# A change to a kernel

A Trainium2 kernel in raw Bass. Each change is traced through the code before it is run; then its result is given, and at the end why.

## The inputs

From the reference program:

~~~python
kernel_name = 'mk_conv_seq_d1_conv_nchw512_aa349c'
_drawn_inputs = setup_inputs
def setup_inputs(seed: int = 0):
    np.random.seed(seed)
    _w = jnp.asarray
    def _rec_inputs():
        import jax
        import jax.numpy as jnp
        _gk = jax.random.key(seed)
        x = -0.000125 + 0.9999 * jax.random.normal(jax.random.fold_in(_gk, 1), (4, 512, 128, 128), jnp.float32)
        return x
    x = _rec_inputs()
    def _L0_conv_setup():
        import jax, jax.numpy as jnp
        import numpy as np
        DIM = 512
        NB = 8
        BS = DIM // NB
        MODES = (64, 33)
        LAM = 0.01
        B, H, W = (4, 128, 128)
        def _complex_linear(zr, zi, wr, wi, br, bi):
            yr = jnp.einsum('bhwni,nij->bhwnj', zr, wr) - jnp.einsum('bhwni,nij->bhwnj', zi, wi) + br
            yi = jnp.einsum('bhwni,nij->bhwnj', zr, wi) + jnp.einsum('bhwni,nij->bhwnj', zi, wr) + bi
            return (yr, yi)
        def _softshrink(y, lam):
            return jnp.sign(y) * jnp.maximum(jnp.abs(y) - lam, 0.0)
        key = jax.random.key(seed)
        ks = jax.random.split(key, 10)
        f32 = jnp.float32
        return {'x': jax.random.normal(ks[0], (B, DIM, H, W), dtype=f32), 'w1_real': jax.random.normal(ks[1], (NB, BS, BS), dtype=f32) * 0.02, 'w1_imag': jax.random.normal(ks[2], (NB, BS, BS), dtype=f32) * 0.02, 'b1_real': jax.random.normal(ks[3], (NB, BS), dtype=f32) * 0.02, 'b1_imag': jax.random.normal(ks[4], (NB, BS), dtype=f32) * 0.02, 'w2_real': jax.random.normal(ks[5], (NB, BS, BS), dtype=f32) * 0.02, 'w2_imag': jax.random.normal(ks[6], (NB, BS, BS), dtype=f32) * 0.02, 'b2_real': jax.random.normal(ks[7], (NB, BS), dtype=f32) * 0.02, 'b2_imag': jax.random.normal(ks[8], (NB, BS), dtype=f32) * 0.02, 'fuse_w': jax.random.normal(ks[9], (DIM, DIM), dtype=f32) * 0.02}
    _L0_conv_all = _L0_conv_setup()
    _L0_conv_in = {k: v for k, v in _L0_conv_all.items() if k in ('w1_real', 'w1_imag', 'b1_real', 'b1_imag', 'w2_real', 'w2_imag', 'b2_real', 'b2_imag', 'fuse_w', )}
    del _L0_conv_all
    return {
        "x": x,
        "L0_conv_w1_real": _L0_conv_in["w1_real"],
        "L0_conv_w1_imag": _L0_conv_in["w1_imag"],
        "L0_conv_b1_real": _L0_conv_in["b1_real"],
        "L0_conv_b1_imag": _L0_conv_in["b1_imag"],
        "L0_conv_w2_real": _L0_conv_in["w2_real"],
        "L0_conv_w2_imag": _L0_conv_in["w2_imag"],
        "L0_conv_b2_real": _L0_conv_in["b2_real"],
        "L0_conv_b2_imag": _L0_conv_in["b2_imag"],
        "L0_conv_fuse_w": _L0_conv_in["fuse_w"],
    }
def setup_inputs(seed=0):
    import zlib
    import numpy as np
    out = dict(_drawn_inputs(seed))
    spreads = {}
    factors = {'L0_conv_w1_real': 8.0,
     'L0_conv_w1_imag': 8.0,
     'L0_conv_b1_real': 8.0,
     'L0_conv_b1_imag': 8.0,
     'L0_conv_w2_real': 8.0,
     'L0_conv_w2_imag': 8.0,
     'L0_conv_b2_real': 8.0,
     'L0_conv_b2_imag': 8.0}
    for name, (base, spread) in spreads.items():
        noise = np.random.default_rng([zlib.crc32(name.encode()), seed]).standard_normal(out[name].shape)
        drawn = base * np.exp(spread * noise) if base else spread * noise
        out[name] = jnp.asarray(drawn.astype(out[name].dtype))
    for name, factor in factors.items():
        out[name] = (out[name] * factor).astype(out[name].dtype)
    return out
~~~

## The kernel

This version passes the check below.

~~~python
import concourse.bass as bass
from concourse import mybir
from contextlib import ExitStack
B, C, H, W = 4, 512, 128, 128
NB, BS = 8, 64
KH, KW = 64, 33
LAM = 0.01
P = 128
CB = C // P
R2 = 2 * KW
SN = 96
NCONST = R2 + 6 * P
XB = 4
XH = 8
XE = 8
X_JOBS = H // XH
S1_JOBS = P // 8
S2_JOBS = (KW + 7) // 8
LN = 352
L_JOBS = KH * KW // LN
T_JOBS = 5
I1_KW = 3
I1_JOBS = KW // I1_KW
EG = [(0, 4), (4, 8), (8, 10), (10, 11)]
TH = 4
TP = TH * W
TILES = H // TH
UN = 4
X_LIST = [("x", j) for j in range(X_JOBS)]
def forward_list(with_next_x):
    xs = iter(X_LIST)
    def some_x(n):
        return [next(xs) for _ in range(n)] if with_next_x else []
    jobs = [("s1", j) for j in range(S1_JOBS)]
    jobs += some_x(1)
    for j in range(S2_JOBS):
        jobs += [("s2", j)] + some_x(1 if j == 0 else 2 if j < 4 else 0)
    layers = [("l1", 0)]
    for j in range(1, L_JOBS):
        layers += [("l1", j), ("l2", j - 1)]
    layers.append(("l2", L_JOBS - 1))
    for n, job in enumerate(layers):
        jobs += [job] + some_x(1 if n % 3 == 1 else 0)
        if job == ("l1", L_JOBS - 1):
            jobs += [("t", 0), ("t", 1)]
    jobs += [("i1", 0), ("i1", 1), ("i1", 2), ("t", 2), ("t", 3), ("i1", 3), ("i1", 4), ("t", 4)]
    for j in range(5, I1_JOBS):
        jobs += some_x(1 if j < 9 else 0) + [("i1", j)]
    return jobs + [("none", 0)] * (-len(jobs) % 4)
MIDDLE, LAST = forward_list(True), forward_list(False)
BEFORE = [[job for job in MIDDLE[n::4] if job[0] != "none"][-1] for n in range(4)]
assert all(stage in ("i1", "x") for stage, _ in BEFORE)
N_MIDDLE = sum(stage != "none" for stage, _ in MIDDLE)
N_IMAGE = X_JOBS + (CB - 1) * N_MIDDLE + sum(stage != "none" for stage, _ in LAST)
assert sum(job[0] == "x" for job in MIDDLE) == X_JOBS and N_IMAGE == CB * N_MIDDLE
def spectral_mix(nc, x, mlp, bias, fuse_t, const, out, spill):
    fp32 = mybir.dt.float32
    fp32r = mybir.dt.float32r
    ALU = mybir.AluOpType
    ACT = mybir.ActivationFunctionType
    x_rows = x.rearrange("b (k c) h w -> (b k) c h w", c=P)
    x_pix = x.rearrange("b (k c) h w -> b c k (h w)", c=P)
    out_pix = out.rearrange("b (k c) h w -> b c k (h w)", c=P)
    spill_r = spill.rearrange("b h m c -> b m h c")
    with ExitStack() as ctx:
        def sb(name, shape, dt=fp32):
            return ctx.enter_context(nc.sbuf_tensor(name, shape, dt))
        def sem(name):
            return ctx.enter_context(nc.semaphore(name))
        cst = sb("cst", [P, NCONST])
        f_w = cst[:, 0:SN]
        f_hr, f_hi, g_hr, g_hi, g_w, ident = [cst[:, R2 + P * n:R2 + P * (n + 1)] for n in range(6)]
        g_w = g_w[0:R2, :]
        fuse_hi = sb("fuse_hi", [P, CB, C], fp32r)
        fuse_lo = sb("fuse_lo", [P, CB, C], fp32r)
        mlp_w = sb("mlp_w", [P, 4, P])
        mlp_b = sb("mlp_b", [P, 4])
        zero = sb("zero", [P, 4, BS])
        xin = sb("xin", [P, XB, XH, W])
        big = sb("big", [P, P * P])
        xT = big[:, :].rearrange("p (h c) -> p h c", c=P)
        xt = big[:, 0:4 * CB * TP].rearrange("p (n k q) -> p n k q", n=4, k=CB)
        et = big[0:R2, 4 * CB * TP:6 * CB * TP].rearrange("p (n h c) -> p n h c", n=2, h=TH)
        ot = big[:, 6 * CB * TP:8 * CB * TP].rearrange("p (n k q) -> p n k q", n=2, k=CB)
        fuse_raw = big[:, 0:CB * C].rearrange("p (k o) -> p k o", k=CB)
        modes = sb("modes", [P, 2, KW * KH])
        modes_k = modes[:, :, :].rearrange("p g (m k) -> p g m k", k=KH)
        u = modes[:, :, :].rearrange("p g n -> p (g n)")[:, 0:2 * CB * TP].rearrange("p (n q) -> p n q", q=TP)
        hid = sb("hid", [P, 2, 2, LN])
        yt = sb("yt", [P, 2, 2, LN])
        clip = sb("clip", [P, 2, LN])
        ymz = sb("ymz", [P, 2, 2, LN])
        with nc.sbuf_tensor("fwd", [P, P * R2], fp32) as fwd:
            Bw = fwd[:, :].rearrange("p (c m) -> p c m", m=R2)
            V = fwd[:, 0:KW * P].rearrange("p (m c) -> p m c", c=P)
        u_hi = sb("u_hi", [P, 2, CB, TP], fp32r)
        u_lo = sb("u_lo", [P, 2, CB, TP], fp32r)
        sb("fwd_rest", [P, P * R2 - 4 * CB * TP])
        E = sb("E", [P, 2, KW, P])
        xearly = E[:, :, :, :].rearrange("p r m c -> p (r m c)")[:, 0:XE * XH * W].rearrange("p (n h w) -> p n h w", n=XE, h=XH)
        ps = ctx.enter_context(nc.psum_tensor("ps", [P, 8, 512], fp32))
        def bank(k, half):
            return ps[:, 2 * (k % 4) + half, :]
        def s1_out(k, half):
            return bank(k, half)[:, 0:4 * SN].rearrange("p (c m) -> p c m", m=SN)[:, :, 0:R2]
        def slot(k, p0):
            return ps[p0:p0 + 64, 2 * (k % 4):2 * (k % 4) + 2, :].rearrange("p a n -> p (a n)")
        fuse_in = sem("fuse_in")
        fuse_hi_ready, fuse_lo_ready = sem("fuse_hi_ready"), sem("fuse_lo_ready")
        zeroed = sem("zeroed")
        w_in, wneg_ready = sem("w_in"), sem("wneg_ready")
        xin_in = [sem(f"xin_in{n}") for n in range(XB)]
        xearly_in = [sem(f"xearly_in{n}") for n in range(XE)]
        job_done = sem("job_done")
        PER = {"x_act": X_JOBS, "x_dve": X_JOBS, "b_act": S1_JOBS, "b_dve": S1_JOBS, "z_act": S2_JOBS, "z_dve": S2_JOBS,
               "h_act": L_JOBS, "y_act": L_JOBS, "v_act": T_JOBS - 1, "v_dve": T_JOBS, "e_act": I1_JOBS, "e_dve": I1_JOBS}
        evac = {n: sem(n) for n in PER}
        CREDIT = {"e_act": I1_JOBS, "e_dve": I1_JOBS}
        clip_ready, ymz_ready, d_ready = sem("clip_ready"), sem("ymz_ready"), sem("d_ready")
        spilled = [sem(f"spilled{n}") for n in range(len(EG))]
        xt_in = [sem(f"xt_in{n}") for n in range(UN)]
        et_in = [sem(f"et_in{n}") for n in range(2)]
        et_first_in = sem("et_first_in")
        i2_done, mix_done = sem("i2_done"), sem("mix_done")
        u_ready, uhi_ready, ulo_ready, out_ready = sem("u_ready"), sem("uhi_ready"), sem("ulo_ready"), sem("out_ready")
        stored = [sem(f"stored{n}") for n in range(2)]
        block = ctx.enter_context(nc.Block())
        def tile_bodies(eng, body):
            body(0, True, False)
            with eng.Fori(1, TILES // UN - 1) as q:
                body(q, False, False)
            body(TILES // UN - 1, False, True)
        OT = 6 * CB * TP
        def output_stored(eng, b):
            for n in range(2):
                eng.wait_ge(stored[n], b * (TILES // 2 * 16) + 16)
        def constants_in(eng):
            for signal in spilled + stored:
                eng.wait_ge(signal, 16)
        def forward(eng, b, job):
            for k in range(len(X_LIST)):
                job(X_LIST, b * N_IMAGE, b, 0, k)
            with eng.Fori(0, CB - 1) as cb:
                for k in range(len(MIDDLE)):
                    job(MIDDLE, b * N_IMAGE + X_JOBS + cb * N_MIDDLE, b, cb, k)
            for k in range(len(LAST)):
                job(LAST, b * N_IMAGE + (X_JOBS + (CB - 1) * N_MIDDLE), b, CB - 1, k)
        X_FIRST = X_JOBS - XE
        X_IMAGE = X_FIRST + (CB - 1) * X_JOBS
        def x_counts(jobs):
            return 0 if jobs is X_LIST else X_JOBS
        @block.sync
        def _(sp):
            sp.dma_start(fuse_raw, fuse_t.rearrange("(k c) o -> c k o", c=P)).then_inc(fuse_in, 16)
            sp.wait_ge(fuse_in, 16)
            def load_rows(g, j):
                sp.dma_start(xin[:, j % XB, :, :], x_rows[g, :, j * XH:(j + 1) * XH, :]).then_inc(xin_in[j % XB], 16)
            with sp.Fori(0, B) as b:
                for j in range(XB):
                    load_rows(b * CB, j)
                for n in range(XE):
                    j = XB + n
                    sp.dma_start(xearly[:, n, :, :], x_rows[b * CB, :, j * XH:(j + 1) * XH, :]).then_inc(xearly_in[n], 16)
                for j in range(XB + XE, X_JOBS):
                    sp.wait_ge(job_done, b * N_IMAGE + (j - XB - XE + 1))
                    load_rows(b * CB, j)
                with sp.Fori(0, CB - 1) as cb:
                    for j in range(X_JOBS):
                        base = b * N_IMAGE + X_JOBS + cb * N_MIDDLE
                        if j < XB:
                            sp.wait_ge(job_done, base)
                        else:
                            sp.wait_ge(job_done, base + (MIDDLE.index(("x", j - XB)) + 1))
                        load_rows(b * CB + cb + 1, j)
                sp.wait_ge(job_done, b * N_IMAGE + (X_JOBS + (CB - 1) * N_MIDDLE + S1_JOBS))
                for n in range(UN):
                    sp.dma_start(xt[:, n, :, :], x_pix[b, :, :, n * TP:(n + 1) * TP]).then_inc(xt_in[n], 16)
                for n in range(len(EG)):
                    sp.wait_ge(spilled[n], b * (CB * 32) + ((CB - 1) * 32 + 16))
                sp.dma_start(et[:, 0, :, 0:C - P], spill_r[b, :, 0:TH, 0:C - P]).then_inc(et_first_in, 16)
                for n in range(len(EG)):
                    sp.wait_ge(spilled[n], b * (CB * 32) + (CB * 32 + 16))
                def load_tiles(q, first, last):
                    for n in range(UN):
                        m = (b * TILES) + (q * UN + n)
                        if not first:
                            sp.wait_ge(out_ready, m * CB - (UN - 1) * CB)
                            sp.dma_start(xt[:, n, :, :], x_pix[b, :, :, bass.ds(q * (UN * TP) + n * TP, TP)]).then_inc(xt_in[n], 16)
                        if not first or n >= 2:
                            sp.wait_ge(i2_done, m * CB - CB)
                        c = C - P if first and n == 0 else 0
                        sp.dma_start(et[:, n % 2, :, c:C], spill_r[b, :, bass.ds(q * (UN * TH) + n * TH, TH), c:C]).then_inc(et_in[n % 2], 16)
                tile_bodies(sp, load_tiles)
        @block.tensor
        def _(pe):
            mm = nc.tensor.matmul
            def taken(stage, j, x_before=0):
                n = j + 1
                return {"x": {"x_act": x_before + n, "x_dve": x_before + n}, "s1": {"b_act": n, "b_dve": n},
                        "s2": {"z_act": n, "z_dve": n}, "l1": {"h_act": n}, "l2": {"y_act": n},
                        "t": {"v_act": min(n, T_JOBS - 1), "v_dve": n}, "i1": {"e_act": n, "e_dve": n}, "none": {}}[stage]
            def forward_job(jobs, base, b, cb, k):
                stage, j = jobs[k]
                g = b * CB + cb
                if stage == "none":
                    return
                def wait_for(inputs):
                    before = {}
                    if k >= 4:
                        before = taken(*jobs[k - 4], x_counts(jobs))
                    elif jobs is not X_LIST and BEFORE[k][0] == "i1":
                        before = {name: n - I1_JOBS for name, n in taken(*BEFORE[k]).items()}
                    for name in {**before, **inputs}:
                        n = max(v[name] for v in (before, inputs) if name in v)
                        pe.wait_ge(evac[name], g * PER[name] + (CREDIT.get(name, 0) + n))
                if stage == "x":
                    wait_for({})
                    early = jobs is X_LIST and XB <= j < XB + XE
                    rows = xearly[:, j - XB, :, :] if early else xin[:, j % XB, :, :]
                    if early:
                        pe.wait_ge(xearly_in[j - XB], b * 16 + 16)
                    else:
                        before = b * (X_IMAGE // XB * 16) + (0 if jobs is X_LIST else X_FIRST // XB * 16)
                        n = (j // XB if jobs is not X_LIST or j < XB else (j - XE) // XB) + 1
                        if jobs is X_LIST:
                            pe.wait_ge(xin_in[j % XB], before + n * 16)
                        else:
                            pe.wait_ge(xin_in[j % XB], cb * (X_JOBS // XB * 16) + before + n * 16)
                    for i in range(XH):
                        last = nc.tensor.transpose(bank(k, i // 4)[:, (i % 4) * P:(i % 4 + 1) * P], rows[:, i, :], ident)
                elif stage == "s1":
                    wait_for({"x_act": X_JOBS, "x_dve": X_JOBS} if j == 0 else {})
                    for i in range(8):
                        last = mm(bank(k, i // 4)[:, (i % 4) * SN:(i % 4 + 1) * SN], xT[:, :, 8 * j + i], f_w, start=True, stop=True)
                elif stage == "s2":
                    wait_for(taken("s1", S1_JOBS - 1))
                    for i in range(min(8, KW - 8 * j)):
                        kw = 8 * j + i
                        o = bank(k, i // 4)[:, (i % 4) * P:(i % 4 + 1) * P]
                        mm(o, Bw[:, :, kw], f_hr, start=True, stop=False)
                        last = mm(o, Bw[:, :, KW + kw], f_hi, start=False, stop=True)
                elif stage == "l1":
                    wait_for(taken("s2", ((j + 1) * LN - 1) // KH // 8))
                    if j == 0:
                        pe.wait_ge(wneg_ready, g + 1)
                    for n in range(2):
                        last = mm(bank(k, n)[:, 0:LN], mlp_w[:, n, :], modes[:, n, j * LN:(j + 1) * LN], start=True, stop=True)
                elif stage == "l2":
                    wait_for(taken("l1", j))
                    for n in range(2):
                        last = mm(bank(k, n)[:, 0:LN], mlp_w[:, 2 + n, :], hid[:, j % 2, n, :], start=True, stop=True)
                elif stage == "t":
                    wait_for({})
                    if j % 2 == 0:
                        pe.wait_ge(d_ready, g * L_JOBS + -(-min(16 * (j // 2 + 1), KW) * KH // LN))
                    cols = [(j % 2, 16 * (j // 2) + 2 * i) for i in range(8)] if j < T_JOBS - 1 else [(0, KW - 2), (1, KW - 2)]
                    for i, (n, kw) in enumerate(cols):
                        last = nc.tensor.transpose(bank(k, i // 4)[:, (i % 4) * P:(i % 4 + 1) * P],
                                                   modes[:, n, kw * KH:(kw + 2) * KH], ident)
                else:
                    kw = I1_KW * j + I1_KW - 1
                    wait_for(taken("t", T_JOBS - 1 if kw == KW - 1 else 2 * (kw // 16) + 1))
                    v = V[:, I1_KW * j:I1_KW * (j + 1), :]
                    mm(bank(k, 0)[:, 0:I1_KW * P], g_hr, v, start=True, stop=True)
                    last = mm(bank(k, 1)[:, 0:I1_KW * P], g_hi, v, start=True, stop=True)
                last.then_inc(job_done, 1)
            constants_in(pe)
            with pe.Fori(0, B) as b:
                forward(pe, b, forward_job)
                for name in ("e_act", "e_dve"):
                    pe.wait_ge(evac[name], b * (CB * I1_JOBS) + (CREDIT[name] + CB * I1_JOBS))
                def inverse_w(m, n, first, blocks=range(CB)):
                    if blocks.stop == CB:
                        pe.wait_ge(et_in[n % 2], m * 8 + (16 if n % 2 == 0 else 8))
                    else:
                        pe.wait_ge(et_first_in, b * 16 + 16)
                    for k in blocks:
                        if not first:
                            pe.wait_ge(u_ready, m * CB - (CB - 1 - k))
                        for h in range(TH):
                            last = mm(ps[:, k, h * W:(h + 1) * W], et[:, n % 2, h, k * P:(k + 1) * P], g_w, start=True, stop=True)
                        last.then_inc(i2_done, 1)
                def mix(n, o, k):
                    w_hi, w_lo = fuse_hi[:, k, o * P:(o + 1) * P], fuse_lo[:, k, o * P:(o + 1) * P]
                    mm(ps[:, CB + o, :], w_hi, u_hi[:, n % 2, k, :], start=(k == 0), stop=False)
                    mm(ps[:, CB + o, :], w_hi, u_lo[:, n % 2, k, :], start=False, stop=False)
                    return mm(ps[:, CB + o, :], w_lo, u_hi[:, n % 2, k, :], start=False, stop=(k == CB - 1))
                def parts_ready(m, k):
                    pe.wait_ge(uhi_ready, m * CB + (k + 1))
                    pe.wait_ge(ulo_ready, m * CB + (k + 1))
                def mix_tiles(q, first, last_body):
                    for n in range(UN):
                        m = (b * TILES) + (q * UN + n)
                        if not (last_body and n == UN - 1):
                            inverse_w(m + 1, n + 1, False)
                        for o in range(CB):
                            if first and n == 0:
                                if o == 0:
                                    parts_ready(m, CB - 1)
                                mix(n, o, CB - 1).then_inc(mix_done, 1)
                                continue
                            pe.wait_ge(out_ready, m * CB - (CB - 1 - o))
                            for k in range(CB):
                                if o == 0:
                                    parts_ready(m, k)
                                last = mix(n, o, k)
                            last.then_inc(mix_done, 1)
                inverse_w(b * TILES, 0, True, range(CB - 1))
                pe.wait_ge(evac["e_act"], CREDIT["e_act"])
                pe.wait_ge(evac["e_dve"], CREDIT["e_dve"])
                pe.wait_ge(fuse_hi_ready, 1)
                pe.wait_ge(fuse_lo_ready, 1)
                for k in range(CB - 1):
                    parts_ready(b * TILES, k)
                    for o in range(CB):
                        mix(0, o, k)
                inverse_w(b * TILES, 0, True, range(CB - 1, CB))
                tile_bodies(pe, mix_tiles)
                pe.wait_ge(out_ready, (b + 1) * (TILES * CB))
        @block.scalar
        def _(act):
            copy = nc.scalar.activation
            def forward_job(jobs, base, b, cb, k):
                stage, j = jobs[k]
                g = b * CB + cb
                if stage == "none":
                    return
                act.wait_ge(job_done, base + (k + 1))
                if stage == "x":
                    if jobs is X_LIST and XH * (j + 1) * P > OT and XH * j * P <= OT:
                        output_stored(act, b)
                    copy(xT[:, XH * j:XH * j + 4, :], bank(k, 0), ACT.Copy).then_inc(evac["x_act"], 1)
                elif stage == "s1":
                    copy(Bw[:, 8 * j:8 * j + 4, :], s1_out(k, 0), ACT.Copy).then_inc(evac["b_act"], 1)
                elif stage == "s2":
                    z = slot(k, 0).rearrange("p (m r h) -> p r m h", r=2, h=KH)
                    n = min(8, KW - 8 * j)
                    copy(modes_k[0:64, 0, 8 * j:8 * j + n, :], z[:, 0, 0:n, :], ACT.Copy)
                    copy(modes_k[64:128, 0, 8 * j:8 * j + n, :], z[:, 1, 0:n, :], ACT.Copy).then_inc(evac["z_act"], 1)
                elif stage == "l1":
                    copy(hid[:, j % 2, 0, :], bank(k, 0)[:, 0:LN], ACT.Gelu, bias=mlp_b[:, 0:1])
                    copy(hid[:, j % 2, 1, :], bank(k, 1)[:, 0:LN], ACT.Gelu, bias=mlp_b[:, 1:2]).then_inc(evac["h_act"], 1)
                elif stage == "l2":
                    if j >= 2:
                        act.wait_ge(clip_ready, g * L_JOBS + (j - 1))
                        act.wait_ge(ymz_ready, g * L_JOBS + (j - 1))
                    copy(yt[:, j % 2, 0, :], bank(k, 0)[:, 0:LN], ACT.Identity, bias=mlp_b[:, 2:3])
                    copy(yt[:, j % 2, 1, :], bank(k, 1)[:, 0:LN], ACT.Identity, bias=mlp_b[:, 3:4]).then_inc(evac["y_act"], 1)
                elif stage == "t":
                    if j < T_JOBS - 1:
                        m, n = 16 * (j // 2), BS * (j % 2)
                        d = slot(k, 0).rearrange("p (i r c) -> p i r c", r=2, c=BS)
                        copy(V[0:64, m:m + 16:2, n:n + BS], d[:, :, 0, :], ACT.Copy)
                        copy(V[64:128, m:m + 16:2, n:n + BS], d[:, :, 1, :], ACT.Copy).then_inc(evac["v_act"], 1)
                else:
                    for n, (lo, _) in enumerate(EG):
                        if j == lo:
                            act.wait_ge(spilled[n], g * 32 + 16)
                    copy(E[:, 0, I1_KW * j:I1_KW * (j + 1), :], bank(k, 0)[:, 0:I1_KW * P], ACT.Copy).then_inc(evac["e_act"], 1)
            act.wait_ge(fuse_in, 16)
            copy(fuse_hi[:, 0:1, :], fuse_raw[:, 0:1, :], ACT.Copy).then_inc(evac["e_act"], CREDIT["e_act"])
            copy(fuse_hi[:, 1:CB, :], fuse_raw[:, 1:CB, :], ACT.Copy).then_inc(fuse_hi_ready, 1)
            act.wait_ge(evac["e_dve"], CREDIT["e_dve"])
            act.wait_ge(fuse_lo_ready, 1)
            with act.Fori(0, B) as b:
                forward(act, b, forward_job)
                def upper_u(m, n, reused):
                    for k in range(CB):
                        act.wait_ge(u_ready, m * CB + (k + 1))
                        if reused:
                            act.wait_ge(mix_done, m * CB - CB)
                        copy(u_hi[:, n % 2, k, :], u[:, (n % 2) * CB + k, :], ACT.Copy).then_inc(uhi_ready, 1)
                upper_u(b * TILES, 0, False)
                def tiles(q, first, last_body):
                    for n in range(UN):
                        m = (b * TILES) + (q * UN + n)
                        if not (last_body and n == UN - 1):
                            upper_u(m + 1, n + 1, not (first and n == 0))
                tile_bodies(act, tiles)
                act.wait_ge(out_ready, (b + 1) * (TILES * CB))
        @block.vector
        def _(dve):
            copy = nc.vector.tensor_copy
            def forward_job(jobs, base, b, cb, k):
                stage, j = jobs[k]
                g = b * CB + cb
                if stage in ("none", "l1"):
                    return
                if stage == "l2":
                    dve.wait_ge(evac["y_act"], g * L_JOBS + (j + 1))
                    if j:
                        dve.wait_ge(d_ready, g * L_JOBS + j)
                    nc.vector.tensor_scalar(clip[:, :, :], yt[:, j % 2, :, :], -LAM, LAM, ALU.max, ALU.min).then_inc(clip_ready, 1)
                    dve.wait_ge(clip_ready, g * L_JOBS + (j + 1))
                    dve.wait_ge(ymz_ready, g * L_JOBS + (j + 1))
                    nc.vector.tensor_tensor(modes[:, :, j * LN:(j + 1) * LN], ymz[:, j % 2, :, :], clip[:, :, :],
                                            ALU.subtract).then_inc(d_ready, 1)
                    return
                dve.wait_ge(job_done, base + (k + 1))
                if stage == "x":
                    if jobs is X_LIST and XH * (j + 1) * P > OT and XH * j * P <= OT:
                        output_stored(dve, b)
                    copy(xT[:, XH * j + 4:XH * j + 8, :], bank(k, 1)).then_inc(evac["x_dve"], 1)
                elif stage == "s1":
                    copy(Bw[:, 8 * j + 4:8 * j + 8, :], s1_out(k, 1)).then_inc(evac["b_dve"], 1)
                elif stage == "s2":
                    z = slot(k, 64).rearrange("p (m r h) -> p r m h", r=2, h=KH)
                    n = min(8, KW - 8 * j)
                    copy(modes_k[0:64, 1, 8 * j:8 * j + n, :], z[:, 0, 0:n, :])
                    copy(modes_k[64:128, 1, 8 * j:8 * j + n, :], z[:, 1, 0:n, :]).then_inc(evac["z_dve"], 1)
                elif stage == "t":
                    d = slot(k, 64).rearrange("p (i r c) -> p i r c", r=2, c=BS)
                    if j < T_JOBS - 1:
                        m, n = 16 * (j // 2), BS * (j % 2)
                        copy(V[0:64, m + 1:m + 16:2, n:n + BS], d[:, :, 0, :])
                        copy(V[64:128, m + 1:m + 16:2, n:n + BS], d[:, :, 1, :]).then_inc(evac["v_dve"], 1)
                    else:
                        v = V[:, KW - 1, :].rearrange("p (i c) -> p i c", c=BS)
                        copy(v[0:64], d[:, 0:2, 0, :])
                        copy(v[64:128], d[:, 0:2, 1, :]).then_inc(evac["v_dve"], 1)
                else:
                    for n, (lo, _) in enumerate(EG):
                        if j == lo:
                            dve.wait_ge(spilled[n], g * 32 + 16)
                    copy(E[:, 1, I1_KW * j:I1_KW * (j + 1), :], bank(k, 1)[:, 0:I1_KW * P]).then_inc(evac["e_dve"], 1)
            dve.wait_ge(fuse_hi_ready, 1)
            dve.wait_ge(evac["e_act"], CREDIT["e_act"])
            for part, signal, n in ((slice(0, 1), evac["e_dve"], CREDIT["e_dve"]), (slice(1, CB), fuse_lo_ready, 1)):
                nc.vector.tensor_tensor(fuse_lo[:, part, :], fuse_raw[:, part, :], fuse_hi[:, part, :].bitcast(fp32),
                                        ALU.subtract).then_inc(signal, n)
            dve.wait_ge(evac["e_dve"], CREDIT["e_dve"])
            dve.wait_ge(fuse_lo_ready, 1)
            with dve.Fori(0, B) as b:
                forward(dve, b, forward_job)
                def form_u(m, q16, n, reused, blocks=range(CB)):
                    dve.wait_ge(xt_in[n % UN], b * (TILES // UN * 16) + q16)
                    for k in blocks:
                        dve.wait_ge(i2_done, m * CB + (k + 1))
                        if reused:
                            dve.wait_ge(uhi_ready, m * CB - (2 * CB - 1 - k))
                            dve.wait_ge(ulo_ready, m * CB - (2 * CB - 1 - k))
                        nc.vector.tensor_tensor(u[:, (n % 2) * CB + k, :], ps[:, k, :], xt[:, n % UN, k, :], ALU.add).then_inc(u_ready, 1)
                    for k in blocks:
                        dve.wait_ge(uhi_ready, m * CB + (k + 1))
                        if reused:
                            dve.wait_ge(mix_done, m * CB - CB)
                        nc.vector.tensor_tensor(u_lo[:, n % 2, k, :], u[:, (n % 2) * CB + k, :], u_hi[:, n % 2, k, :].bitcast(fp32),
                                                ALU.subtract).then_inc(ulo_ready, 1)
                form_u(b * TILES, 16, 0, False, range(CB - 1))
                form_u(b * TILES, 16, 0, False, range(CB - 1, CB))
                def tiles(q, first, last_body):
                    for n in range(UN):
                        m = (b * TILES) + (q * UN + n)
                        if not (last_body and n == UN - 1):
                            form_u(m + 1, q * 16 + (16 if n < UN - 1 else 32), n + 1, not (first and n == 0))
                        if not first or n >= 2:
                            dve.wait_ge(stored[n % 2], m * 8 + (16 if n % 2 == 0 else 8))
                        for o in range(CB):
                            dve.wait_ge(mix_done, m * CB + (o + 1))
                            nc.vector.tensor_tensor(ot[:, n % 2, o, :], ps[:, CB + o, :], xt[:, n, o, :], ALU.add).then_inc(out_ready, 1)
                tile_bodies(dve, tiles)
                dve.wait_ge(out_ready, (b + 1) * (TILES * CB))
        @block.gpsimd
        def _(pool):
            parts = len(spilled + stored)
            for n, signal in enumerate(spilled + stored):
                part = slice(n * NCONST // parts, (n + 1) * NCONST // parts)
                pool.dma_start(cst[:, part], const[:, part]).then_inc(signal, 16)
            nc.gpsimd.memset(zero[:, :, :], 0.0).then_inc(zeroed, 1)
            pool.wait_ge(zeroed, 1)
            with pool.Fori(0, B) as b:
                with pool.Fori(0, CB) as cb:
                    g = b * CB + cb
                    pool.dma_start(mlp_w[:, :, :], mlp[cb, :, :, :]).then_inc(w_in, 16)
                    pool.dma_start(mlp_b[:, :], bias[cb, :, :]).then_inc(w_in, 16)
                    pool.wait_ge(w_in, g * 32 + 32)
                    nc.gpsimd.tensor_tensor(mlp_w[64:128, :, 0:BS], zero[64:128, :, :], mlp_w[64:128, :, 0:BS],
                                            ALU.subtract).then_inc(wneg_ready, 1)
                    for j in range(L_JOBS):
                        pool.wait_ge(evac["y_act"], g * L_JOBS + (j + 1))
                        if j >= 2:
                            pool.wait_ge(d_ready, g * L_JOBS + (j - 1))
                        nc.gpsimd.tensor_tensor(ymz[:, j % 2, :, :], yt[:, j % 2, :, :], modes[:, :, j * LN:(j + 1) * LN],
                                                ALU.subtract).then_inc(ymz_ready, 1)
                    for n, (lo, hi) in enumerate(EG):
                        for name in ("e_act", "e_dve"):
                            pool.wait_ge(evac[name], g * I1_JOBS + (CREDIT[name] + hi))
                        for ri in range(2):
                            pool.dma_start(spill[b, :, ri * KW + I1_KW * lo:ri * KW + I1_KW * hi, bass.ds(cb * P, P)],
                                           E[:, ri, I1_KW * lo:I1_KW * hi, :]).then_inc(spilled[n], 16)
                def tiles(q, first, last_body):
                    for n in range(UN):
                        m = (b * TILES) + (q * UN + n)
                        pool.wait_ge(out_ready, m * CB + CB)
                        pool.dma_start(out_pix[b, :, :, bass.ds(q * (UN * TP) + n * TP, TP)], ot[:, n % 2, :, :]).then_inc(stored[n % 2], 16)
                tile_bodies(pool, tiles)
            for n in range(2):
                pool.wait_ge(stored[n], 16 + B * TILES // 2 * 16)
def transform_constants():
    import numpy as np
    t = 2 * np.pi * np.outer(np.arange(H), np.arange(KH)) / H
    f = 2 * np.pi * np.outer(np.arange(W), np.arange(KW)) / W
    ck = np.where(np.arange(KW) == 0, 1.0, 2.0)[None, :]
    g_w = np.zeros((P, W))
    g_w[0:R2] = np.concatenate([(ck * np.cos(f)).T, -(ck * np.sin(f)).T], 0) / H
    parts = [np.concatenate([np.cos(f), -np.sin(f)], 1) / W,
             np.concatenate([np.cos(t), -np.sin(t)], 1), np.concatenate([np.sin(t), np.cos(t)], 1),
             np.concatenate([np.cos(t).T, -np.sin(t).T], 0), np.concatenate([np.sin(t).T, np.cos(t).T], 0),
             g_w, np.eye(P)]
    return np.concatenate(parts, 1).astype(np.float32)
def kernel(x, L0_conv_w1_real, L0_conv_w1_imag, L0_conv_b1_real, L0_conv_b1_imag,
           L0_conv_w2_real, L0_conv_w2_imag, L0_conv_b2_real, L0_conv_b2_imag, L0_conv_fuse_w):
    import numpy as np
    import concourse.bacc as bacc
    from concourse.bass_utils import run_bass_kernel_spmd
    def stacked(wr, wi):
        wr, wi = np.asarray(wr), np.asarray(wi)
        return np.concatenate([np.concatenate([wr, wi], 2), np.concatenate([wi, wr], 2)], 1)
    layers = [stacked(L0_conv_w1_real, L0_conv_w1_imag), stacked(L0_conv_w2_real, L0_conv_w2_imag)]
    mlp = np.stack([w.reshape(CB, 2, P, P) for w in layers], 1).transpose(0, 3, 1, 2, 4).reshape(CB, P, 4, P)
    biases = [np.concatenate([np.asarray(r), np.asarray(i)], 1) for r, i in
              ((L0_conv_b1_real, L0_conv_b1_imag), (L0_conv_b2_real, L0_conv_b2_imag))]
    bias = np.stack([v.reshape(CB, 2, P) for v in biases], 1).transpose(0, 3, 1, 2).reshape(CB, P, 4)
    arrays = {"x": x, "mlp": mlp, "bias": bias, "fuse_t": np.asarray(L0_conv_fuse_w).T, "const": transform_constants()}
    arrays = {n: np.ascontiguousarray(a) for n, a in arrays.items()}
    nc = bacc.Bacc("TRN2", target_bir_lowering=False, num_devices=1)
    aps = [nc.dram_tensor(n, a.shape, mybir.dt.float32, kind="ExternalInput").ap() for n, a in arrays.items()]
    out = nc.dram_tensor("out", (B, C, H, W), mybir.dt.float32, kind="ExternalOutput").ap()
    spill = nc.dram_tensor("spill", (B, H, R2, C), mybir.dt.float32, kind="Internal").ap()
    spectral_mix(nc, *aps, out, spill)
    r = run_bass_kernel_spmd(nc, [arrays], core_ids=[0])
    return r.results[0]["out"]
~~~

## The check

Each version is built for the chip and then run in the instruction-level simulator with its race detector on. The run must end, and the outputs must be finite and agree with the reference within bounds. A version can fail by a data race, a semaphore race, a deadlock, NaN or inf, wrong values, a read of memory that it has not written, or a refusal by the build. The simulator fills memory that was never written with NaN and refuses most reads of bytes that still belong to an earlier tile.

## Change 1, to the kernel above

~~~diff
--- before.py
+++ after.py
@@ -46,12 +46,16 @@
     jobs += [("i1", 0), ("i1", 1), ("i1", 2), ("t", 2), ("t", 3), ("i1", 3), ("i1", 4), ("t", 4)]
     for j in range(5, I1_JOBS):
         jobs += some_x(1 if j < 9 else 0) + [("i1", j)]
-    return jobs + [("none", 0)] * (-len(jobs) % 4)
+    for n in range(-len(jobs) % 4):
+        jobs.insert(jobs.index(("s2", n)) + 1, ("none", 0))
+    return jobs
 MIDDLE, LAST = forward_list(True), forward_list(False)
+def jobs_up_to(jobs, k):
+    return sum(stage != "none" for stage, _ in jobs[:k + 1])
 BEFORE = [[job for job in MIDDLE[n::4] if job[0] != "none"][-1] for n in range(4)]
 assert all(stage in ("i1", "x") for stage, _ in BEFORE)
-N_MIDDLE = sum(stage != "none" for stage, _ in MIDDLE)
-N_IMAGE = X_JOBS + (CB - 1) * N_MIDDLE + sum(stage != "none" for stage, _ in LAST)
+N_MIDDLE = jobs_up_to(MIDDLE, len(MIDDLE))
+N_IMAGE = X_JOBS + (CB - 1) * N_MIDDLE + jobs_up_to(LAST, len(LAST))
 assert sum(job[0] == "x" for job in MIDDLE) == X_JOBS and N_IMAGE == CB * N_MIDDLE
 def spectral_mix(nc, x, mlp, bias, fuse_t, const, out, spill):
     fp32 = mybir.dt.float32
@@ -170,7 +174,7 @@
                         if j < XB:
                             sp.wait_ge(job_done, base)
                         else:
-                            sp.wait_ge(job_done, base + (MIDDLE.index(("x", j - XB)) + 1))
+                            sp.wait_ge(job_done, base + jobs_up_to(MIDDLE, MIDDLE.index(("x", j - XB))))
                         load_rows(b * CB + cb + 1, j)
                 sp.wait_ge(job_done, b * N_IMAGE + (X_JOBS + (CB - 1) * N_MIDDLE + S1_JOBS))
                 for n in range(UN):
@@ -207,7 +211,7 @@
                 def wait_for(inputs):
                     before = {}
                     if k >= 4:
-                        before = taken(*jobs[k - 4], x_counts(jobs))
+                        before = taken(*next(jobs[i] for i in range(k - 4, -1, -4) if jobs[i][0] != "none"), x_counts(jobs))
                     elif jobs is not X_LIST and BEFORE[k][0] == "i1":
                         before = {name: n - I1_JOBS for name, n in taken(*BEFORE[k]).items()}
                     for name in {**before, **inputs}:
@@ -325,7 +329,7 @@
                 g = b * CB + cb
                 if stage == "none":
                     return
-                act.wait_ge(job_done, base + (k + 1))
+                act.wait_ge(job_done, base + jobs_up_to(jobs, k))
                 if stage == "x":
                     if jobs is X_LIST and XH * (j + 1) * P > OT and XH * j * P <= OT:
                         output_stored(act, b)
@@ -396,7 +400,7 @@
                     nc.vector.tensor_tensor(modes[:, :, j * LN:(j + 1) * LN], ymz[:, j % 2, :, :], clip[:, :, :],
                                             ALU.subtract).then_inc(d_ready, 1)
                     return
-                dve.wait_ge(job_done, base + (k + 1))
+                dve.wait_ge(job_done, base + jobs_up_to(jobs, k))
                 if stage == "x":
                     if jobs is X_LIST and XH * (j + 1) * P > OT and XH * j * P <= OT:
                         output_stored(dve, b)
~~~

### Trace

1. The diff in order.
- `forward_list`: the `("none", 0)` pads move from the tail to just after `("s2", n)`. This shifts the PSUM slot (`k % 4`) of every later job.
- `jobs_up_to`: new helper that counts real jobs in `jobs[:k + 1]`.
- `N_MIDDLE`, `N_IMAGE`: recomputed with the helper.
- `load_rows` wait in sync: the `job_done` target uses the helper.
- PE `wait_for`: looks back in steps of 4 past pads, touching the `evac` semaphores.
- ACT and DVE: the `job_done` target uses the helper.
- `BEFORE` is unedited, but its content changes.

2. Lengths. MIDDLE has 16 s1, 5 s2, 12 layer, 5 t and 11 i1 jobs, which is 49, plus 16 x: 1 + 7 + 4 + 4. That is 65 real jobs and `-65 % 4` = 3 pads, total 68. LAST has 49 + 3 = 52. The `range` argument is evaluated once, so the growing list does not alter it. `("s2", 0)`, `("s2", 1)` and `("s2", 2)` exist in both lists. N_IMAGE = 16 + 3·65 + 49 = 260 = 4·65, so the assert holds. The slice `[:len + 1]` is harmless.

3. MIDDLE laid out: 0-15 s1, 16 x0, 17 s2_0, 18 none, 19 x1, 20 s2_1, 21 none, 22 x2, 23 x3, 24 s2_2, 25 none, 26 x4, 27 x5, 28 s2_3, 29 x6, 30 x7, 31 s2_4, 32 l1_0, 33 l1_1, 34 x8, 35 l2_0, ... 44 l1_5, 45 t0, 46 t1, 47 l2_4, 48 x11, 49 l2_5, 50-52 i1_0..2, 53 t2, 54 t3, 55-56 i1_3..4, 57 t4, 58 x12, 59 i1_5, ... 64 x15, 65 i1_8, 66 i1_9, 67 i1_10. LAST: 16 s2_0, 17 none, 18 s2_1, 19 none, 20 s2_2, 21 none, 22 s2_3, 23 s2_4, 24 l1_0, ... 45 t4, 46-51 i1_5..10. Both lengths are multiples of 4, so slot phase carries over between lists.

4. Do the `job_done` targets match the increments? PE returns on "none" without an increment. At k=16 the target is base+17; at k=19 (x1) real jobs through k are 19, the 19th increment; at k=67 it is base+65. The old `k + 1` would have given 68 there, but all three readers changed. For X_LIST the helper equals k+1. Sync: x0 gives base+17, x11 at 48 gives 49 − 3 = 46, which is its ordinal. The unedited `+ S1_JOBS` wait counts 16 jobs that precede every pad in LAST. Counts agree.

5. Slot reuse past a pad. PE evaluates `next(jobs[i] for i in range(k - 4, -1, -4) if jobs[i][0] != "none")`.
- MIDDLE k=22: 18 is none, 14 is s1_14, so b_act and b_dve ≥ g·16+15.
- MIDDLE k=29: 25 none, 21 none, 17 is s2_0, so z_act and z_dve ≥ g·5+1.
- LAST k=23: 19 none, 15 is s1_15. LAST k=25: 21 none, 17 none, 13 is s1_13.
- Index 0-15 is real in both lists, so `next` never runs out. `taken(*job, x_counts(jobs))` is legal Python.
The true last user of each slot is waited for, so no PE write meets an ACT or DVE read of the same bank there.

6. Slot reuse across lists. `BEFORE` is now [x15, i1_8, i1_9, i1_10]; the assert `stage in ("i1", "x")` holds. For k=1, 2, 3 the waits are g·11+11−2, −1 and 0, exactly the previous image block's i1_8, i1_9, i1_10. For g=0 these are 9, 10, 11, all met by the CREDIT increment of 11. For k=0 `before` is empty since `BEFORE[0]` is x. Is slot 0 then unguarded? s1_0 calls `wait_for({"x_act": X_JOBS, "x_dve": X_JOBS})`, giving g·16+16. x15 in MIDDLE of g−1 counts (g−1)·16+16+16, the same number. That closes slot 0. After X_LIST, slots 0-3 hold x12..x15, and s1_0's wait covers all of them before s1_1 is issued.

7. s1_0 formerly waited for all 11 e evacuations; it now does not. Did that order something else? Its evacuation writes `Bw`, which shares `fwd` with `V`, read last by i1_10. ACT and DVE wait for job_done ≥ base+1, beyond i1_10's increment, and matmuls complete in program order by the Trainium skill's TensorE page. E is not touched by s1; its writers wait on `spilled`. The suspicion closes.

8. Does a data dependency rest on old slot distance?
- s2 waits for all b counts through `taken("s1", S1_JOBS - 1)`.
- l1_0 waits z ≥ 1, l1_1 z ≥ 2, l1_5 z ≥ 5 by explicit formula, so its reads of `modes` are covered.
- l2_j waits h_act ≥ j+1. ACT rewrites `hid[:, j % 2]` after l1_j's job_done; l2_{j−2} precedes l1_j in the list (l1_0, l1_1, l2_0, l1_2).
- t0 waits d_ready ≥ g·6+3, t2 and t4 wait 6.
- i1_0 waits t1's evacuation, i1_5 t3's, i1_10 t4's: v_act 4 and v_dve 5.
- x0's evacuation overwrites xT only after base+17, past all s1 reads.
All of these are explicit or follow relative job order, which the pads leave intact.

9. t4 is a special user: ACT does not read it. Job k+4 = 61 (i1_6) waits v_act ≥ 4 and v_dve ≥ 5. The slot's earlier reader, t2 at 53, was itself waited for by t4 at 57. For l1 and l2 only ACT reads the slot, and `h_act` or `y_act` covers both banks. A DVE reader before them was waited for when they were issued.

10. Loads: in the loop over MIDDLE, `load_rows` for row j ≥ 4 overwrites xin[j % 4], last read by x job j−4, whose exact ordinal is waited for. For j < 4 the wait is base, after every earlier x job. The `xin_in` counts use x numbers only and do not see pads.

11. Deadlock? Each new PE wait is on an evacuation of a job earlier in the same order. ACT and DVE process that order; DVE l2_j needs y_act and ymz, pool needs y_act j+1 and d_ready j−1. The e evacuations need spills of the previous block, whose inputs come from earlier i1 jobs. No wait names a later PE job.

12. End of LAST: indices 48-51 are i1_7..10, one per slot. PE then waits e counts to CREDIT + (b+1)·44 before `inverse_w` and `mix` use all eight banks. The later X_LIST starts after `out_ready` is full. This closes.

13. No semaphore gains a new incrementer, no operand shape changes and no memory is added. The riskiest new access is s1_0 writing slot 0 after x15 with an empty `before`; `wait_for({"x_act": X_JOBS, "x_dve": X_JOBS} if j == 0 else {})` closes it. The slots behind pads are closed by the look-back loop. No fault was found, so the forecast is a pass.

Verdict before the run: it passes the check (chance of passing: 95 in 100).

### Result

The version passed the check.

## Why change 1 passed

A near version deadlocked:

~~~text
DeadlockException: Deadlock detected!
simulate(): machine quiescent with 17 timeline(s) still parked — deadlock:
  Core 0: PE waits for ACT, ACT waits for PE.
  The program has branches, so an instruction said to be still to come may never run.
  Core 0: PE is stuck at I-1238 (Matmult, kernel.py:253): h_act (Sem125) is 0 and must be >= 1. ACT I-3521 (Activation, kernel.py:344) would add 1, but comes 1 instruction after I-3520, where ACT is stuck; 11 more instructions would add to it.
[cut]
~~~

From that version to this one:

~~~diff
--- before.py
+++ after.py
@@ -51,8 +51,10 @@
     return jobs
 MIDDLE, LAST = forward_list(True), forward_list(False)
+def jobs_up_to(jobs, k):
+    return sum(stage != "none" for stage, _ in jobs[:k + 1])
 BEFORE = [[job for job in MIDDLE[n::4] if job[0] != "none"][-1] for n in range(4)]
 assert all(stage in ("i1", "x") for stage, _ in BEFORE)
-N_MIDDLE = sum(stage != "none" for stage, _ in MIDDLE)
-N_IMAGE = X_JOBS + (CB - 1) * N_MIDDLE + sum(stage != "none" for stage, _ in LAST)
+N_MIDDLE = jobs_up_to(MIDDLE, len(MIDDLE))
+N_IMAGE = X_JOBS + (CB - 1) * N_MIDDLE + jobs_up_to(LAST, len(LAST))
 assert sum(job[0] == "x" for job in MIDDLE) == X_JOBS and N_IMAGE == CB * N_MIDDLE
 def spectral_mix(nc, x, mlp, bias, fuse_t, const, out, spill):
@@ -173,5 +175,5 @@
                             sp.wait_ge(job_done, base)
                         else:
-                            sp.wait_ge(job_done, base + (MIDDLE.index(("x", j - XB)) + 1))
+                            sp.wait_ge(job_done, base + jobs_up_to(MIDDLE, MIDDLE.index(("x", j - XB))))
                         load_rows(b * CB + cb + 1, j)
                 sp.wait_ge(job_done, b * N_IMAGE + (X_JOBS + (CB - 1) * N_MIDDLE + S1_JOBS))
@@ -328,5 +330,5 @@
                 if stage == "none":
                     return
-                act.wait_ge(job_done, base + (k + 1))
+                act.wait_ge(job_done, base + jobs_up_to(jobs, k))
                 if stage == "x":
                     if jobs is X_LIST and XH * (j + 1) * P > OT and XH * j * P <= OT:
@@ -399,5 +401,5 @@
                                             ALU.subtract).then_inc(d_ready, 1)
                     return
-                dve.wait_ge(job_done, base + (k + 1))
+                dve.wait_ge(job_done, base + jobs_up_to(jobs, k))
                 if stage == "x":
                     if jobs is X_LIST and XH * (j + 1) * P > OT and XH * j * P <= OT:
~~~

The riskiest place is the `job_done` target. PE returns on `"none"` without an increment, so with pads inside the list the number of increments up to job k is no longer `k + 1`. The changed lines wait for `base + jobs_up_to(jobs, k)`, which counts only real jobs. This rule comes from the code.

The near version kept `base + (k + 1)`. In MIDDLE, `("l1", 0)` stands at k = 32, after three pads, so ACT waits for base + 33. PE has then finished everything through x8 at k = 34, which is 35 − 3 = 32 increments. Its next job is `("l2", 0)` at k = 35, and that waits for `h_act` >= 1.

The message fits. PE is at a Matmult with `h_act` 0, and ACT is stuck one instruction before the one that would add 1, so at the first of the two Gelu copies. That this is the first MIDDLE pass, with base 16 and `job_done` 48 against 49, is worked out from the code, not printed.

In the kernel before the change the pads were at the tail, so `k + 1` was exact for every real job. Slot reuse past pads is kept by the look-back in `range(k - 4, -1, -4)`, and slot 0 across lists by the `x_act`/`x_dve` wait of `("s1", 0)`.

On a chip. No chip run of this version is shown, and a pass in the simulator leaves that open.

The trace in hindsight. Step 4 decided it: it compared PE's increments with the waiters' targets and found them equal, with 67 + 1 = 68 as the old target against 65 real jobs. It did not follow the old target to the circular wait at `("l2", 0)`; the near run shows that. Steps 5 and 6 closed slot reuse by look-back and by equal counts g·16+16. The pass settles, for the simulator only, the doubts of step 7 about the dropped e waits and of step 11 about a cycle. No step rested on left-out lines.

To carry over. When placeholder entries that do not increment a semaphore move into the middle of a job list, recount every wait target derived from a list index as the number of real increments so far, and check that look-backs for slot reuse skip the placeholders to the last real user.
